# A change to a kernel

A Trainium2 kernel in raw Bass. Each change is traced through the code before it is run; then its result is given, and at the end why.

## The inputs

From the reference program:

~~~python
kernel_name = 'mk_audio_tower_d1_tok_audfeat512_r4_6cce78'
~~~

The reference program's inputs, by name, type and shape:

~~~text
x: float32 [64, 750, 128]
L0_tok_W: float32 [128, 2048]
L0_tok_b: float32 [128]
L0_attn_gamma: float32 [128]
L0_attn_beta: float32 [128]
L0_attn_wq1: float32 [512, 128]
L0_attn_wqd: float32 [512, 3]
L0_attn_wk1: float32 [512, 128]
L0_attn_wkd: float32 [512, 3]
L0_attn_wv1: float32 [512, 128]
L0_attn_wvd: float32 [512, 3]
L0_attn_wout: float32 [128, 512]
L0_ffn_gate_weight: float32 [16, 128]
L0_ffn_w1: float32 [16, 512, 128]
L0_ffn_w2: float32 [16, 128, 512]
~~~

## The kernel

This version passes the check below. Parts that the changes do not touch are left out, as marked.

~~~python
from contextlib import ExitStack
import concourse.bass as bass
from concourse import mybir
F32 = mybir.dt.float32
F32R = mybir.dt.float32r
BF16 = mybir.dt.bfloat16
I32 = mybir.dt.int32
U32 = mybir.dt.uint32
ALU = mybir.AluOpType
ACT = mybir.ActivationFunctionType
AXX = mybir.AxisListType.X
B, T, D = 64, 750, 128
P, S = 16, 8
NT = 93
MR = NT + 1
H, DH = 8, 64
E, F = 16, 512
EPS = 1e-5
GB = 4
NG = B // GB
GM = GB * MR
PIECE = 2 * GM
NPIECE = NG * GB
GT = GB * NT
QB = H * DH // 128
NBLK = 3 * QB
CAP = B * NT + 128
ROWS = E * CAP + 128
NTILE = (2 * B * NT + E * 127) // 128
FB = F // 128
ROUND, QUAD = 12, 4
FULL_AFTER = 11
EARLY = 36
NRE = 24
W1P = E * F // (2 * GB)
ESTRIDE = 32
FIRST = 8
EINV = 0.36787944117144233
C_IOTA, C_BASE, C_TILE, C_BLK, C_REP, C_END = 0, E, 2 * E, 2 * E + 1, 2 * E + 1 + GB, 2 * E + 1 + GB + 128
def build(nc, x, w_tok, b_tok, gamma, beta, wq, wk, wv, cq, ck, cv, w_out, w_gate, w1, w2,
          c_ident, c_bias, c_tri, c_misc, out):
    rows = nc.dram_tensor("expert_rows", [ROWS, D], F32, kind="Internal").ap()
    ctx = ExitStack()
    with ctx:
        def sb(name, shape, dt=F32):
            return ctx.enter_context(nc.sbuf_tensor(name, shape, dt))
        def sem(name):
            return ctx.enter_context(nc.semaphore(name))
        with ExitStack() as phase0:
            first_raw = {q: phase0.enter_context(nc.sbuf_tensor(f"x_first_raw{q}", [D, PIECE], F32)) for q in range(2, FIRST)}
            first_pair = {q: [phase0.enter_context(nc.sbuf_tensor(f"x_first_{part}{q}", [D, PIECE + 2], F32R))
                              for part in ("hi", "lo")] for q in range(2, FIRST)}
        w1s = sb("w1s", [D, E * F])
        mean = sb("mean", [128, FB, E * ESTRIDE])
        rwT = sb("rwT", [128, NG * NT])
        vrow = [sb(f"vrow{u}", [NT, H, DH]) for u in range(2)]
        hn = [sb(f"hn{u}", [NT, GB, D]) for u in range(2)]
        hnT = sb("hnT", [D, GT])
        hot = sb("hot", [NT, 2 * GB, E])
        sel = sb("sel", [NT, 2 * GB, E])
        wsel = sb("wsel", [NT, 2 * GB, E])
        btok = sb("btok", [D, 1])
        gam = sb("gam", [D, 1])
        bet = sb("bet", [D, 1])
        taps = sb("taps", [D, NBLK, 3])
        wout = sb("wout", [128, QB, D])
        wgate = sb("wgate", [D, E])
        ident = sb("ident", [128, 128])
        bias = sb("bias", [NT, 2, GT], BF16)
        ident16 = sb("ident16", [128, 128], BF16)
        tri = sb("tri", [NT, NT], BF16)
        ones16 = sb("ones16", [NT, 128], BF16)
        misc = sb("misc", [128, C_END])
        half = sb("half", [NT, GB])
        einv = sb("einv", [NT, GB])
        zeros = sb("zeros", [128, D])
        tokT = sb("tokT", [D, GT])
        resid = sb("resid", [NT, B * D])
        stat = sb("stat", [NT, GB, 6])
        mv = sb("mv", [NT, GB, 2])
        veps = sb("veps", [NT, GB])
        rstd = sb("rstd", [NT, GB])
        nmean = sb("nmean", [NT, GB])
        shift = sb("shift", [NT, GB])
        xn = sb("xn", [NT, GB, D])
        xnT = sb("xnT", [D, GT])
        qkv = [sb(f"qkv{u}", [128, NBLK, GB, NT]) for u in range(2)]
        early = qkv[1][:].rearrange("p k b n -> p (k b n)")
        bias32, tri32 = early[:NT, 0:2 * GT], early[:NT, 2 * GT:2 * GT + NT]
        early0 = qkv[0][:].rearrange("p k b n -> p (k b n)")
# ... lines 91 to 109 left out
        slot = [sb(f"slot{u}", [NT, 2 * GB], I32) for u in range(2)]
        rw = sb("rw", [NT, GB, ESTRIDE])
        cnt = sb("cnt", [128, E])
        cnti = sb("cnti", [128, E], I32)
        cntt = sb("cntt", [128, E], I32)
        tcol = sb("tcol", [128, 8])
        taili = sb("taili", [1, E], I32)
        cnt_e, fl_e, tend_e, past_e, used_e, ones_e = (sb(f"{name}_e", [128, E]) for name in
                                                       ("cnt", "fl", "tend", "past", "used", "ones"))
        cnti_e, cntt_e = (sb(f"{name}_e", [128, E], I32) for name in ("cnti", "cntt"))
        tcol_e = sb("tcol_e", [128, 8])
        tab_e = sb("tab_e", [1, 2 * 128], I32)
        NR, NX, NO = 6, 4, 2
        DOWN_COLS = 128 // ESTRIDE
        OUT_ROWS = ((0, 80), (80, NT))
        AHEAD = 3
        late = [qkv[u][:].rearrange("p k b n -> p (k b n)") for u in range(2)]
        act = [late[0][:, k * F:(k + 1) * F] for k in range(NX)]
        wtile = [late[0][:, (NX + k) * F:(NX + k + 1) * F] for k in range(NX)]
        part = sb("part", [128, NTILE, FB])
        act_e = act + [late[1][:, k * F:(k + 1) * F] for k in range(3)] + [late[1][:, 2336:2336 + F]]
        NA = len(act_e)
        partT = late[1][:, 512:1024]
        ymix = late[1][:, 2 * GB * D:2 * GB * D + D]
        spare = late[1][:, 3 * GB * D:]
        ysb = spare[:, 1924:1924 + D]
        with ExitStack() as phase1:
            def split_sb(name, shape):
                return tuple(phase1.enter_context(nc.sbuf_tensor(f"{name}_{part}", shape, F32R)) for part in ("hi", "lo"))
            x_hi, x_lo = zip(*(split_sb(f"x{u}", [D, PIECE + 2]) for u in range(2)))
            x_raw = [phase1.enter_context(nc.sbuf_tensor(f"x_raw{u}", [D, PIECE], F32)) for u in range(2)]
            wtok_hi, wtok_lo = split_sb("wtok", [D, GB, 4, D])
            wqkv_hi, wqkv_lo = split_sb("wqkv", [D, NBLK, 128])
            xnT_hi, xnT_lo = zip(*(split_sb(f"xnT{u}", [D, GT]) for u in range(2)))
        xs = [sb(f"xs{k}", [128, D]) for k in range(NR)]
        xsE = [sb(f"xsE{k}", [128, D]) for k in range(NRE)]
        xsQ = [sb(f"xsQ{u}", [D, QUAD * 128]) for u in range(2)]
        xsT = [xsQ[0][:, k * 128:(k + 1) * 128] for k in range(NX)]
        w2s = [sb(f"w2_{j}", [128, E, D]) for j in range(FB)]
        owner = spare[:, 280:280 + E]
        tab = spare[0:1, 500:500 + 2 * 128].bitcast(I32)
        ntl, mine, tend, past, pastt, invc = (spare[:, 400 + k * E:400 + (k + 1) * E] for k in range(6))
        psTP = ctx.enter_context(nc.psum_tensor("psTP", [128, 4, 512], F32))
        psSO = ctx.enter_context(nc.psum_tensor("psSO", [128, 4, 512], F32))
        psTok, psP, psV = psTP[:, 0, :], [psTP[:, 1, :], psTP[:, 2, :]], psTP[:, 3, :]
        psS, psO = psSO[:, 0:2, :], psSO[:, 2:4, :]
        psMix = [psTP, psSO]
        psWout = psO[:NT, 0, 384:512]
        psLate = psP[1][:NT, 384:512]
        psTot = psO[:, 1, 0:E]
        psRT = psV[:, 384:384 + NT]
        psPT = [psO[:NT, 0, 0:GT], psV[:NT, 0:GT]]
        psHn = psO[:, 1, 0:GT]
        psGate = psO[:NT, 1, 384:448]
        psRank = psO[:NT, 1, 448:512]
        idxf = psO[:NT, 1, 384:392].rearrange("p (k b) -> p k b", k=2)
        wden = psO[:NT, 1, 392:396]
        wts = psO[:NT, 1, 396:404].rearrange("p (k b) -> p k b", k=2)
        slotf = psO[:NT, 1, 404:412]
        def sums(t):
            if not isinstance(t, int) or t <= NG:
                return psS[:NT, :, 4 * NT:4 * NT + 4], psS[:NT, :, 4 * NT + 4:4 * NT + 8]
            bank = psTok if t == NG + 1 else psP[0]
            return tuple(bank[:NT, at:at + 8].rearrange("p (a h) -> p a h", a=2) for at in (496, 504))
        psOut = [psX4[:NT, :, :] for psX4 in psMix]
        psX = [psS[:, 0, :], psS[:, 1, :], psV, psTok]
        psUp = [psO[:, 0, :], psO[:, 1, :], psP[0], psP[1]]
        x_in = [sem(f"x_in{u}") for u in range(2)]
        x_first = {k: sem(f"x_first{k}") for k in range(1, FIRST // 2)}
        small_in, attn_w_in, proj_w_in, expert_w_in, zero_tile_out = (
            sem("small_in"), sem("attn_w_in"), sem("proj_w_in"), sem("expert_w_in"), sem("zero_tile_out"))
        tok_w_in = [sem(f"tok_w_in{s}") for s in range(GB)]
        late_w_in = sem("late_w_in")
        wtok_hi_done, wtok_lo_done, wqkv_hi_done, wqkv_lo_done, pads_ready = (
            sem("wtok_hi_done"), sem("wtok_lo_done"), sem("wqkv_hi_done"), sem("wqkv_lo_done"), sem("pads_ready"))
        half_ready = sem("half_ready")
        consts_ready, zeros_ready, taps_ready, bias_cast, rwzero_ready = (
            sem("consts_ready"), sem("zeros_ready"), sem("taps_ready"), sem("bias_cast"), sem("rwzero_ready"))
        x_hi_done, x_lo_done = sem("x_hi_done"), sem("x_lo_done")
        tap_mm, tok_evac, tok_tr, res_evac = sem("tap_mm"), sem("tok_evac"), sem("tok_tr"), sem("res_evac")
# ... lines 190 to 199 left out
        a_evac, out_mm, res_add = sem("a_evac"), sem("out_mm"), sem("res_add")
# ... lines 201 to 214 left out
        dve_step, tcol_ready, table_mm, table_ready, tail_ready, tails_out = (
            sem("dve_step"), sem("tcol_ready"), sem("table_mm"), sem("table_ready"), sem("tail_ready"), sem("tails_out"))
        early_step, early_tcol, early_mm, early_table = (
            sem("early_step"), sem("early_tcol"), sem("early_mm"), sem("early_table"))
        xs_in = [sem(f"xs_in{k}") for k in range(NR)]
        xs_early = [sem(f"xs_early{k}") for k in range(NRE)]
        xs_tr, xs_evac, up_mm, silu_done, sum_mm = (
            sem("xs_tr"), sem("xs_evac"), sem("up_mm"), sem("silu_done"), sem("sum_mm"))
        w_dve_ready, w_act_ready, tile_sum, part_tr, part_evac, mean_ready, down_mm, y_evac, y_rep, ymix_ready = (
            sem("w_dve_ready"), sem("w_act_ready"), sem("tile_sum"), sem("part_tr"), sem("part_evac"), sem("mean_ready"),
            sem("down_mm"), sem("y_evac"), sem("y_rep"), sem("ymix_ready"))
        mean_zero, mix_mm, out_add = sem("mean_zero"), sem("mix_mm"), sem("out_add")
        out_done = [sem(f"out_done{p}") for p in range(2)]
        ACT_PIECES = {(0, 0): (2, 3), (0, 1): (4,), (0, 2): (5,), (0, 3): (6,), (1, 0): (7,), (1, 1): (), (1, 2): ()}
        POOL_PIECES = {**ACT_PIECES, (0, 0): (1, 2), (0, 1): (3, 4)}
        iota = misc[:NT, C_IOTA:C_IOTA + E]
        def heads(psum, width):
            return psum[:NT, :, 0:4 * width].rearrange("p a (h c) -> p a h c", c=width)
        def wait(eng, s, value):
            if isinstance(value, int) and value <= 0:
                return
            eng.wait_ge(s, value)
        passed = sem("passed")
        def raw(q):
            if isinstance(q, int) and 2 <= q < FIRST:
                return first_raw[q][:, :]
            return None
        def x_pair(q, u):
            if isinstance(q, int) and q in first_pair:
                return first_pair[q]
            return x_hi[u], x_lo[u]
        def wait_x(eng, t, s):
            q = t * GB + s
            if isinstance(q, int) and 2 <= q < FIRST:
                eng.wait_ge(x_first[q // 2], 32)
            elif isinstance(q, int) and q < 2:
                eng.wait_ge(x_in[q], 16)
            else:
                eng.wait_ge(x_in[s % 2], t * (16 * GB // 2) + (16 * (s // 2) + 16 - 16 * (FIRST // 2 - 1)))
        def ln_slot(t):
            return 1 if isinstance(t, int) and t <= 2 else 2
        def wait_apart(eng, s, value):
            wait(eng, s, value)
            if not isinstance(value, int):
                eng.sem_inc(passed, 1)
        class Stage:
            def more(self, t, s):
                return not isinstance(t, int) or t * GB + s + 1 < NPIECE
            def __init__(self, on):
                self.tok, self.norm, self.proj, self.attn, self.gate, self.scat = on
                self.last = self.gate
        def stages(t):
            return Stage([0 <= t - k < NG for k in range(6)])
        WARM = 22
        FULL = Stage([True] * 6)
        LOOP_FROM, LOOP_PAIRS = 6, (NG - 8) // 2
        LAST_T = NG + 4
        def run(eng, step):
            for t in range(LOOP_FROM):
                step(t, t % 2, stages(t))
            with eng.Fori(0, LOOP_PAIRS) as r:
                for t in range(LOOP_FROM, LOOP_FROM + 2):
                    step(r * 2 + t, t % 2, FULL)
            for t in range(LOOP_FROM + 2 * LOOP_PAIRS, LAST_T + 1):
                step(t, t % 2, stages(t))
        def fetch_tiles(eng, first):
            eng.wait_ge(table_ready, 1)
            for u in range(2):
                eng.wait_ge(scattered[u], 16 * B)
            eng.wait_ge(zero_tile_out, 16)
            eng.wait_ge(tails_out, 16 * E)
            def fetch(i, k):
                start = eng.value_load(tab[0:1, bass.ds(i, 1)], min_val=0, max_val=E * CAP)
                wait(eng, xs_tr, i - (NR - 1))
                eng.dma_start(xs[k][:, :], rows[bass.ds(start, 128), :]).then_inc(xs_in[k], 16)
            for k in range(first, NR, 2):
                fetch(EARLY + k, k)
            with eng.Fori(EARLY // NR + 1, NTILE // NR) as r:
                for k in range(first, NR, 2):
                    fetch(r * NR + k, k)
        def fetch_early(eng, first, count):
            if first == 0:
                eng.wait_ge(early_table, 1)
                for u in range(2):
                    eng.wait_ge(scattered[u], 16 * 2 * GB * ((FULL_AFTER + 1 - u) // 2))
            for i in range(first, first + count):
                start = eng.value_load(tab_e[0:1, i:i + 1], min_val=0, max_val=E * CAP)
                wait(eng, xs_tr, i - (NRE - 1))
                eng.dma_start(xsE[i % NRE][:, :], rows[bass.ds(start, 128), :]).then_inc(xs_early[i % NRE], 16)
        BY_ACT = (1, 3, 6, 8, 11)
        def copies(k):
            return k % ROUND in BY_ACT
        def run_tiles(eng, body):
            for k in range(ROUND):
                body(EARLY // ROUND, k)
            with eng.Fori(EARLY // ROUND + 1, NTILE // ROUND - 1) as r:
                for k in range(ROUND):
                    body(r, k)
            for k in range(ROUND):
                body(NTILE // ROUND - 1, k)
        def exists(i):
            return not isinstance(i, int) or i < NTILE
        def expert(eng, copy, i, k, done):
            table = tab_e if isinstance(i, int) and i < EARLY else tab
            at = eng.value_load(table[0:1, bass.ds(i + 128, 1)], min_val=0, max_val=(E - 1) * F)
            wait_apart(eng, up_mm, i - (NX - 1))
            copy(wtile[k % NX][:, :], w1s[:, bass.ds(at, F)]).then_inc(done, 1)
        def at(t, s, *slots):
            return isinstance(t, int) and (t - NG, s) in slots
        def late_slot(t, s):
            return at(t, s, (2, 0), (2, 1), (2, 2), (2, 3), (3, 0))
        LAST_QUADS = range(4, EARLY // QUAD)
        TABLE_QUAD = 4
        def copies_early(i):
            return i % ROUND in BY_ACT or 2 * QUAD <= i < 3 * QUAD
        ACT_EARLY = sum(copies_early(i) for i in range(EARLY))
        def tails(eng):
            for e in range(E):
                start = eng.value_load(taili[0:1, e:e + 1], min_val=0, max_val=E * CAP)
                eng.dma_start(rows[bass.ds(start, 128), :], zeros[:, :]).then_inc(tails_out, 16)
        def store(eng, part):
            lo, hi = OUT_ROWS[part]
            for g in range(NG):
                eng.wait_ge(out_add, g + 1)
                eng.dma_start(out[g * GB:(g + 1) * GB, lo:hi, :].rearrange("b t d -> t b d"),
                              resid[lo:hi, g * GB * D:(g + 1) * GB * D].rearrange("t (b d) -> t b d", d=D))\
                    .then_inc(out_done[part], 16)
            eng.wait_ge(out_done[part], 16 * NG)
        block = ctx.enter_context(nc.Block())
        @block.sync
        def _(sp):
            def load(q, u):
                sp.dma_start(x_raw[u][:, :], x[:, bass.ds(q * PIECE, PIECE)]).then_inc(x_in[u], 16)
            for u in range(2):
                load(u, u)
            for q in range(2, 4):
                sp.dma_start(raw(q), x[:, q * PIECE:(q + 1) * PIECE]).then_inc(x_first[q // 2], 16)
            for dst, src in ((btok[:, :], b_tok), (ident[:, :], c_ident), (gam[:, :], gamma), (bet[:, :], beta),
                             (misc[:, :], c_misc)):
                sp.dma_start(dst, src).then_inc(small_in, 16)
            def load_first(q):
                sp.dma_start(raw(q), x[:, q * PIECE:(q + 1) * PIECE]).then_inc(x_first[q // 2], 16)
            load_first(4)
            for dst, src in ((wqkv_raw[:, 0:QB, :], wq), (wqkv_raw[:, QB:2 * QB, :], wk), (wqkv_raw[:, 2 * QB:, :], wv),
                             (taps[:, 0:QB, :], cq), (taps[:, QB:2 * QB, :], ck), (taps[:, 2 * QB:, :], cv)):
                sp.dma_start(dst, src).then_inc(proj_w_in, 16)
            for q in range(5, FIRST):
                load_first(q)
            for q in range(FIRST, FIRST + 2):
                sp.wait_ge(x_lo_done, q - FIRST + 1)
                load(q, q % 2)
            for dst, src in ((bias32[:, :], c_bias), (tri32[:, :], c_tri), (wout[:, :, :], w_out), (wgate[:, :], w_gate)):
                sp.dma_start(dst, src).then_inc(attn_w_in, 16)
            with sp.Fori(FIRST // 2, NPIECE // 2 - 1) as r:
                for u in range(2):
                    sp.wait_ge(x_lo_done, r * 2 + (u + 1))
                    load(r * 2 + (u + 2), u)
            sp.wait_ge(tap_mm, NPIECE)
            sp.dma_start(w2s[0][:, :, :], w2[:, 0, :, :]).then_inc(late_w_in, 16)
            sp.wait_ge(zeros_ready, 1)
            sp.dma_start(rows[E * CAP:ROWS, :], zeros[:, :]).then_inc(zero_tile_out, 16)
            fetch_early(sp, 0, NRE)
            sp.wait_ge(proj_mm, NG * NBLK)
            for j in range(1, FB):
                sp.dma_start(w2s[j][:, :, :], w2[:, j, :, :]).then_inc(late_w_in, 16)
            fetch_early(sp, NRE, EARLY - NRE)
            sp.wait_ge(tail_ready, 1)
            tails(sp)
            fetch_tiles(sp, 0)
            store(sp, 0)
        @block.tensor
        def _(pe):
            def split_product(dst, w_hi, w_lo, x_hi, x_lo, start, stop):
                nc.tensor.matmul(dst, w_hi, x_hi, start=start, stop=False)
                nc.tensor.matmul(dst, w_hi, x_lo, start=False, stop=False)
                return nc.tensor.matmul(dst, w_lo, x_hi, start=False, stop=stop)
            def tok_taps(t, s, first, count):
                if first == 0:
                    pe.wait_ge(x_lo_done, t * GB + (s + 1))
# ... lines 394 to 396 left out
                    if s == 0:
                        wait(pe, tok_evac, t)
                hi, lo = x_pair(t * GB + s, s % 2)
                for j in range(first, first + count):
                    at = (j // 2) * GM + j % 2
# ... lines 402 to 406 left out
            def proj(t, u, f, k):
# ... lines 408 to 417 left out
                split_product(psP[(k + 1) % 2][:, 0:GT], wqkv_hi[:, k, :], wqkv_lo[:, k, :], xnT_hi[u][:, :], xnT_lo[u][:, :],
                              start=True, stop=True).then_inc(proj_mm, 1)
            def weights_ready_early(i):
                by_act = sum(copies_early(q) for q in range(i + 1))
                if copies_early(i):
                    pe.wait_ge(w_act_ready, by_act)
                else:
                    pe.wait_ge(w_dve_ready, i + 1 - by_act)
            def weights_ready(r, k):
                by_act = sum(copies(q) for q in range(k + 1))
                r = r - EARLY // ROUND
                if copies(k):
                    pe.wait_ge(w_act_ready, r * len(BY_ACT) + (ACT_EARLY + by_act))
                else:
                    pe.wait_ge(w_dve_ready, r * (ROUND - len(BY_ACT)) + (EARLY - ACT_EARLY + k + 1 - by_act))
            def turn_quad(q):
                wait(pe, xs_evac, QUAD * q)
                for c in range(QUAD):
                    i = q * QUAD + c
                    pe.wait_ge(xs_early[i % NRE], 16 * (i // NRE + 1))
                    nc.tensor.transpose(psTok[:, c * 128:(c + 1) * 128], xsE[i % NRE][:, :], ident[:, :]).then_inc(xs_tr, 1)
            def up_quad(q, first, count):
                for c in range(first, first + count):
# ... lines 441 to 444 left out
                    if i < 2:
                        pe.wait_ge(conv_done, NG * NBLK)
                        pe.wait_ge(res_add, B - 1)
                    for j in range(FB):
                        mm = nc.tensor.matmul(psP[i % 2][:, j * 128:(j + 1) * 128], wtile[i % NX][:, j * 128:(j + 1) * 128],
# ... lines 450 to 470 left out
            def turn_prob(t, f, s, n):
# ... lines 472 to 474 left out
                else:
                    wait(pe, res_add, n - 1)
                pe.wait_ge(v_evac, n)
                if f.scat and s == 1:
# ... lines 479 to 483 left out
            def turn_values(t, u, f, s, n):
                if s == 0:
                    pe.wait_ge(conv_done, (t - 2) * NBLK)
                wait(pe, p_evac, n * 2)
                for j in range(QB):
                    mm = nc.tensor.transpose(psV[:NT, j * 128:(j + 1) * 128],
                                             qkv[1 - u][:, 2 * QB + j, s, :], ident[:, :])
                mm.then_inc(v_tr, 1)
            def weigh(s, n):
                pe.wait_ge(p_evac, n * 2)
                pe.wait_ge(v_evac, n)
                for hh in range(4):
                    for a in range(2):
                        mm = nc.tensor.matmul(psO[64 * a:64 * a + 64, 0, hh * NT:(hh + 1) * NT],
                                              vrow[(s + 1) % 2][:, 2 * hh + a, :], probT[:, a, hh, :],
                                              start=True, stop=True)
                mm.then_inc(pv_mm, 1)
            pe.wait_ge(zeros_ready, 1)
            def zero_products(dst, count):
                for _ in range(count):
                    nc.tensor.matmul(dst[:, 0:128], zeros[:, :], zeros[:, :], start=True, stop=True)
            zero_products(psV, WARM)
            def out_product(n, dst):
                pe.wait_ge(a_evac, n)
                if dst is psLate:
                    pe.wait_ge(res_add, n - 1)
                for j in range(QB):
                    mm = nc.tensor.matmul(dst, attnT[:, j, :], wout[:, j, :],
                                          start=(j == 0), stop=(j == QB - 1))
                mm.then_inc(out_mm, 1)
# ... lines 514 to 620 left out
            def turn(r, k):
                i = r * ROUND + k
                pe.wait_ge(xs_in[k % NR], (r - EARLY // ROUND) * (16 * ROUND // NR) + (16 * (k // NR) + 16))
                wait(pe, xs_evac, i - (NX - 1))
                nc.tensor.transpose(psX[k % NX][:, 0:128], xs[k % NR][:, :], ident[:, :]).then_inc(xs_tr, 1)
            def up(r, k):
                i = r * ROUND + k
                weights_ready(r, k)
                pe.wait_ge(xs_evac, i + 1)
                wait(pe, silu_done, i - (NX - 1))
                for j in range(FB):
                    mm = nc.tensor.matmul(psUp[k % NX][:, j * 128:(j + 1) * 128], wtile[k % NX][:, j * 128:(j + 1) * 128],
                                          xsT[k % NX][:, :], start=True, stop=True)
                mm.then_inc(up_mm, 1)
            def tile(r, k):
                if exists(r * ROUND + (k + AHEAD)):
                    turn(r, k + AHEAD)
                up(r, k)
            turn_quad(4)
            up_quad(3, 2, 2)
            for q in LAST_QUADS:
# ... lines 642 to 649 left out
                if q == TABLE_QUAD:
                    pe.wait_ge(tcol_ready, 1)
                    pe.wait_ge(rwT_evac, NG)
                    for c in range(2):
                        mm = nc.tensor.matmul(psV[0:1, c * 128:(c + 1) * 128], tcol[:, c:c + 1], ident[:, :],
# ... lines 655 to 665 left out
            for j in range(FB):
                mm = nc.tensor.matmul(psV[:, j * E:(j + 1) * E], partT[:NTILE, j * 128:(j + 1) * 128],
                                      owner[:NTILE, :], start=True, stop=True)
            mm.then_inc(sum_mm, 1)
            pe.wait_ge(mean_ready, 1)
            pe.wait_ge(late_w_in, 16 * FB)
            for q in range(E // DOWN_COLS):
                for j in range(FB):
                    for c in range(DOWN_COLS):
                        e = q * DOWN_COLS + c
                        mm = nc.tensor.matmul(psTok[c * ESTRIDE:(c + 1) * ESTRIDE, 0:D],
                                              mean[:, j, e * ESTRIDE:(e + 1) * ESTRIDE], w2s[j][:, e, :],
                                              start=(q == 0 and j == 0), stop=(q == E // DOWN_COLS - 1 and j == FB - 1))
            mm.then_inc(down_mm, 1)
            pe.wait_ge(y_evac, 1)
            nc.tensor.matmul(psV[:, 128:256], misc[:, C_REP:C_REP + 128], ysb[:, :], start=True,
                             stop=True).then_inc(y_rep, 1)
            pe.wait_ge(ymix_ready, 1)
            def mix(g, u):
                wait(pe, out_add, g - (NO - 1))
                for b in range(GB):
                    mm = nc.tensor.matmul(psOut[u][:, b, 0:D], rwT[b * ESTRIDE:(b + 1) * ESTRIDE, g * NT:(g + 1) * NT],
                                          ymix[b * ESTRIDE:(b + 1) * ESTRIDE, :], start=True, stop=True)
                mm.then_inc(mix_mm, 1)
            for g in range(NG):
                mix(g, g % NO)
        @block.scalar
        def _(ac):
            for s in range(GB):
                ac.dma_start(wtok_raw[:, s, :, :], w_tok[:, s, :, :]).then_inc(tok_w_in[s], 16)
            def high(q, u):
                src = raw(q)
                if src is None:
                    wait(ac, tap_mm, q - 1)
                    src = x_raw[u][:, :]
                nc.scalar.activation(x_pair(q, u)[0][:, 0:PIECE], src, ACT.Copy).then_inc(x_hi_done, 1)
            def tap2(t, u, k):
                wait(ac, proj_mm, (t - 2) * NBLK + (k + 1))
                if k == 0 and isinstance(t, int) and t == 2:
                    ac.wait_ge(taps_ready, 1)
                    ac.wait_ge(wqkv_lo_done, 1)
                nc.scalar.activation(qkv[u][:, k, :, :], psP[(k + 1) % 2][:, 0:GT].rearrange("p (b n) -> p b n", n=NT),
                                     ACT.Copy, scale=taps[:, k, 2:3]).then_inc(tap2_done, 1)
# ... lines 709 to 716 left out
            def normalise(g, rstd, shift, dst, s_shift, s_done):
                wait_apart(ac, s_shift, g + 1)
                for b in range(GB):
                    i = nc.scalar.activation(dst[:, b, :], resid[:, bass.ds(g * (GB * D) + b * D, D)], ACT.Identity,
                                             bias=shift[:, b:b + 1], scale=rstd[:, b:b + 1])
                i.then_inc(s_done, 1)
            def attn_copy(n):
                ac.wait_ge(pv_mm, n)
                wait(ac, out_mm, n - 1)
                nc.scalar.activation(attnT[:, :, :].rearrange("p j n -> p (j n)"), psO[:, 0, 0:GT],
                                     ACT.Copy).then_inc(a_evac, 1)
            def exponentials(t, a):
                den, _ = sums(t)
                for hh in range(4):
                    i = nc.scalar.activation(prob[:, a, hh, :], psS[:NT, a, hh * NT:(hh + 1) * NT], ACT.Exp,
                                             bias=rmin[:, a, hh:hh + 1], scale=-1.0,
                                             accum_out=den[:, a, hh:hh + 1])
                i.then_inc(exp_done, 1)
            def quad_copy(q):
                ac.wait_ge(xs_tr, QUAD * (q + 1))
                wait(ac, up_mm, QUAD * (q - 1))
                nc.scalar.activation(xsQ[q % 2][:, :], psTok[:, :], ACT.Copy).then_inc(xs_evac, QUAD)
            def silu_quad(q, first, count):
                for c in range(first, first + count):
                    i = q * QUAD + c
                    ac.wait_ge(up_mm, i + 1)
                    wait(ac, tile_sum, i - (NA - 1))
                    nc.scalar.activation(act_e[i % NA][:, :], psP[i % 2][:, :], ACT.Silu).then_inc(silu_done, 1)
                    if copies_early(i + NX) if i + NX < EARLY else copies(i + NX):
                        expert(ac, lambda d, w: nc.scalar.activation(d, w, ACT.Copy), i + NX, i + NX, w_act_ready)
            def step(t, u, f):
                for s in range(GB):
# ... lines 749 to 820 left out
                    if at(t, s, (2, 3)):
                        ac.wait_ge(early_table, 1)
                        ac.wait_ge(expert_w_in, 16 * 2 * GB)
                        ac.wait_ge(v_tr, (NG - 1) * GB)
                        ac.wait_ge(s_mm, (NG - 1) * GB)
                    if f.norm and s == 3:
                        wait(ac, xnT_evac, t)
# ... lines 828 to 847 left out
                    if f.scat and s == 0:
                        wait(ac, rwT_tr, t - 4)
                        nc.scalar.activation(rwT[:, bass.ds((t - 5) * NT, NT)], psRT, ACT.Copy).then_inc(rwT_evac, 1)
            run(ac, step)
            def silu(i, k):
                ac.wait_ge(up_mm, i + 1)
                wait(ac, tile_sum, i - (NX - 1))
                nc.scalar.activation(act[k][:, :], psUp[k][:, :], ACT.Silu).then_inc(silu_done, 1)
            def xs_copy(i, k):
                ac.wait_ge(xs_tr, i + 1)
                wait(ac, up_mm, i - (NX - 1))
                nc.scalar.activation(xsT[k][:, :], psX[k][:, 0:128], ACT.Copy).then_inc(xs_evac, 1)
            def tile(r, k):
                i = r * ROUND + k
                if exists(i + AHEAD):
                    xs_copy(i + AHEAD, (k + AHEAD) % NX)
                silu(i, k % NX)
                if exists(i + NX) and copies(k + NX):
                    expert(ac, lambda d, w: nc.scalar.activation(d, w, ACT.Copy), i + NX, k + NX, w_act_ready)
            quad_copy(4)
            silu_quad(3, 2, 2)
            for q in LAST_QUADS:
                if q == LAST_QUADS[-1]:
                    ac.wait_ge(table_ready, 1)
                silu_quad(q, 0, 2)
                if q + 1 in LAST_QUADS:
                    quad_copy(q + 1)
                    silu_quad(q, 2, 2)
            xs_copy(EARLY, 0)
            xs_copy(EARLY + 1, 1)
            silu_quad(LAST_QUADS[-1], 2, 1)
            xs_copy(EARLY + 2, 2)
            silu_quad(LAST_QUADS[-1], 3, 1)
            run_tiles(ac, tile)
            store(ac, 1)
        @block.vector
        def _(dve):
            nc.vector.memset(zeros[:, :], 0.0).then_inc(zeros_ready, 1)
            nc.vector.memset(rw[:, :, :], 0.0).then_inc(rwzero_ready, 1)
            dve.wait_ge(zeros_ready, 1)
            for buf in x_hi + x_lo:
                nc.vector.tensor_copy(buf[:, PIECE:PIECE + 2], zeros[:, 0:2]).then_inc(pads_ready, 1)
            for s in range(GB):
                dve.wait_ge(wtok_hi_done, s + 1)
                nc.vector.tensor_tensor(wtok_lo[:, s, :, :], wtok_raw[:, s, :, :], wtok_hi[:, s, :, :].bitcast(F32),
                                        ALU.subtract).then_inc(wtok_lo_done, 1)
# ... lines 894 to 897 left out
            nc.vector.tensor_copy(base[0][:, :], misc[:, C_BASE:C_BASE + E]).then_inc(consts_ready, 1)
            dve.wait_ge(rwzero_ready, 1)
            dve.wait_ge(consts_ready, 1)
            def conv(t, u, k):
                src = psP[(k + 1) % 2][:, 0:GT].rearrange("p (b n) -> p b n", n=NT)
                dst = qkv[u][:, k, :, :]
                wait(dve, tap2_done, (t - 2) * NBLK + (k + 1))
                nc.vector.scalar_tensor_tensor(dst[:, :, 1:NT], src[:, :, 0:NT - 1], taps[:, k, 1:2], dst[:, :, 1:NT],
                                               ALU.mult, ALU.add).then_inc(tap1_done, 1)
                wait(dve, tap1_done, (t - 2) * NBLK + (k + 1))
                nc.vector.scalar_tensor_tensor(dst[:, :, 2:NT], src[:, :, 0:NT - 2], taps[:, k, 0:1], dst[:, :, 2:NT],
                                               ALU.mult, ALU.add).then_inc(conv_done, 1)
            def residual(n, src):
                dve.wait_ge(out_mm, n)
                res = resid[:, bass.ds((n - 1) * D, D)]
                nc.vector.tensor_tensor(res, src, res, ALU.add).then_inc(res_add, 1)
            def stats(g, stat, mv, s_stat, s_mv):
                for b in range(GB):
                    i = nc.vector.bn_stats(stat[:, b, :], resid[:, bass.ds(g * (GB * D) + b * D, D)])
                i.then_inc(s_stat, 1)
                wait_apart(dve, s_stat, g + 1)
                for b in range(GB):
                    i = nc.vector.bn_aggr(mv[:, b, :], stat[:, b, :])
                i.then_inc(s_mv, 1)
            early = [0]
            def early_link(ins):
                early[0] += 1
                ins.then_inc(early_step, 1)
                dve.wait_ge(early_step, early[0])
            def early_piece(s):
# ... lines 928 to 941 left out
                if s == 2:
# ... lines 943 to 945 left out
                    early_link(nc.vector.tensor_scalar(tcol_e[:, 0:1], tcol_e[:, 3:4], float(CAP), tcol_e[:, 6:7],
                                                       ALU.mult, ALU.add))
                    nc.vector.tensor_scalar(tcol_e[:, 1:2], tcol_e[:, 3:4], float(F), None, ALU.mult).then_inc(early_tcol, 1)
                if s == 3:
                    early_link(nc.vector.tensor_scalar(tcol_e[:, 5:6], tile_no, float(EARLY), None, ALU.is_lt))
# ... lines 951 to 955 left out
            def tile_total(i, src):
                wait_apart(dve, silu_done, i + 1)
                nc.vector.tensor_reduce(part[:, bass.ds(i, 1), :].rearrange("p i j -> p (i j)"),
                                        src[:, :].rearrange("p (j n) -> p j n", n=128), AXX, ALU.add)\
                    .then_inc(tile_sum, 1)
            def first_weights():
                dve.wait_ge(expert_w_in, 16 * 2 * GB)
                dve.wait_ge(v_tr, (NG - 1) * GB)
                for k in range(NX):
                    if not copies_early(k):
                        expert(dve, nc.vector.tensor_copy, k, k, w_dve_ready)
            def sum_quad(q, first=0, count=QUAD):
                for c in range(first, first + count):
                    i = q * QUAD + c
                    tile_total(i, act_e[i % NA])
                    if not (copies_early(i + NX) if i + NX < EARLY else copies(i + NX)):
                        expert(dve, nc.vector.tensor_copy, i + NX, i + NX, w_dve_ready)
            def step(t, u, f):
                for s in range(GB):
# ... lines 975 to 1003 left out
                    if f.gate and s == 1:
                        wait(dve, res_add, (t - 3) * GB)
                        stats(t - 4, stat2, mv2, ln2_stat, ln2_mv)
                    if at(t, s, (3, 1)):
# ... lines 1008 to 1057 left out
            def choose(g):
                wait(dve, topi_done, g + 1)
                nc.vector.tensor_copy(idxf, topi[:, :, 0:2].rearrange("p b k -> p k b")).then_inc(idxf_done, 1)
                wait(dve, idxf_done, g + 1)
                nc.vector.tensor_tensor(hot[:, :, :], iota.unsqueeze(1).broadcast_to([NT, 2 * GB, E]),
                                        idxf.rearrange("p k b -> p (k b)").unsqueeze(2)
                                        .broadcast_to([NT, 2 * GB, E]), ALU.is_equal).then_inc(hot_done, 1)
                wait(dve, hot_done, g + 1)
                with nc.allow_low_precision(reason="sums of zeros and ones"):
                    nc.vector.tensor_reduce(mask[:, :], hot[:, :, :].rearrange("p (k b) e -> p (b e) k", k=2), AXX, ALU.add)\
                        .then_inc(mask_done, 1)
            def rank(g, u):
                wait(dve, rank_mm, g + 1)
                was = base[u]
                nc.vector.tensor_tensor(psRank.rearrange("p (b e) -> p b e", e=E),
                                        psRank.rearrange("p (b e) -> p b e", e=E),
                                        was[:NT, :].unsqueeze(1).broadcast_to([NT, GB, E]), ALU.add)\
                    .then_inc(pos_done, 1)
                nc.vector.tensor_tensor(base[1 - u][:, :], was[:, :], psTot, ALU.add).then_inc(base_done, 1)
            def place(g, u):
                wait(dve, egap_done, g + 1)
                nc.vector.tensor_scalar(wden, egap[:, :], 1.0, None, ALU.add).then_inc(wden_done, 1)
                wait(dve, wden_done, g + 1)
                nc.vector.reciprocal(wts[:, 0, :], wden).then_inc(w0_done, 1)
# ... lines 1082 to 1088 left out
                wait(dve, sel_done, g + 1)
                nc.vector.tensor_reduce(slotf, sel[:, :, :], AXX, ALU.add).then_inc(slotf_done, 1)
                wait(dve, w1_done, g + 1)
                nc.vector.tensor_tensor(wsel[:, :, :], hot[:, :, :],
                                        wts.rearrange("p k b -> p (k b)").unsqueeze(2)
                                        .broadcast_to([NT, 2 * GB, E]), ALU.mult).then_inc(wsel_done, 1)
                wait(dve, slotf_done, g + 1)
                nc.vector.tensor_copy(slot[u][:, :], slotf).then_inc(slot_done, 1)
                wait(dve, wsel_done, g + 1)
                wait(dve, rwT_evac, g)
                nc.vector.tensor_reduce(rw[:, :, 0:E], wsel[:, :, :].rearrange("p (k b) e -> p b e k", k=2), AXX, ALU.add)\
                    .then_inc(rw_done, 1)
                wait(dve, base_done, g + 1)
            run(dve, step)
            steps = [0]
            def link(ins):
                steps[0] += 1
                ins.then_inc(dve_step, 1)
                dve.wait_ge(dve_step, steps[0])
            last = base[NG % 2]
            nc.vector.tensor_copy(taili[:, :], last[0:1, :]).then_inc(tail_ready, 1)
            sum_quad(2, 1, 3)
            link(nc.vector.tensor_tensor(cnt[:, :], last[:, :], misc[:, C_BASE:C_BASE + E], ALU.subtract))
            link(nc.vector.tensor_scalar(cnti[:, :], cnt[:, :], 127.0, None, ALU.add))
            link(nc.vector.tensor_scalar(cntt[:, :], cnti[:, :], 7, None, ALU.arith_shift_right))
            link(nc.vector.tensor_copy(ntl[:, :], cntt[:, :]))
            link(nc.vector.tensor_tensor(ntl[:, :], ntl[:, :], used_e[:, :], ALU.subtract))
            link(nc.vector.tensor_tensor_scan(tend[:, :], ones_e[:, :], ntl[:, :], float(EARLY), ALU.mult, ALU.add))
            link(nc.vector.tensor_scalar(past[:, :], tend[:, :], misc[:, C_TILE:C_TILE + 1], None, ALU.is_le))
            link(nc.vector.tensor_reduce(tcol[:, 3:4], past[:, :], AXX, ALU.add))
            link(nc.vector.tensor_tensor(pastt[:, :], past[:, :], tend[:, :], ALU.mult))
            link(nc.vector.tensor_reduce(tcol[:, 4:5], pastt[:, :], AXX, ALU.max))
# ... lines 1121 to 1132 left out
            link(nc.vector.tensor_scalar(tcol[:, 0:1], tcol[:, 3:4], float(CAP), tcol[:, 6:7], ALU.mult, ALU.add))
            nc.vector.tensor_scalar(invc[:, :], cnt[:, :], 1.0, None, ALU.max).then_inc(tcol_ready, 1)
            dve.wait_ge(tcol_ready, 1)
            link(nc.vector.reciprocal(invc[:, :], invc[:, :]))
# ... lines 1137 to 1140 left out
            for q in range(TABLE_QUAD + 1, EARLY // QUAD):
                sum_quad(q)
                if q == EARLY // QUAD - 2:
                    nc.vector.memset(mean[:, :, :], 0.0).then_inc(mean_zero, 1)
            def tile(r, k):
                i = r * ROUND + k
                tile_total(i, act[k % NX])
                if exists(i + NX) and not copies(k + NX):
                    expert(dve, nc.vector.tensor_copy, i + NX, k + NX, w_dve_ready)
            run_tiles(dve, tile)
            dve.wait_ge(part_tr, 1)
            nc.vector.tensor_copy(partT[:NTILE, :], psTok[:NTILE, :]).then_inc(part_evac, 1)
            dve.wait_ge(sum_mm, 1)
            dve.wait_ge(mean_zero, 1)
            nc.vector.tensor_tensor(mean[:, :, 0:E * ESTRIDE:ESTRIDE + 1], psV[:, 0:FB * E].rearrange("p (j e) -> p j e", e=E),
                                    invc[:, :].unsqueeze(1).broadcast_to([128, FB, E]), ALU.mult)\
                .then_inc(mean_ready, 1)
            dve.wait_ge(down_mm, 1)
            nc.vector.tensor_copy(ysb[:, :], psTok[:, 0:D]).then_inc(y_evac, 1)
            dve.wait_ge(y_rep, 1)
            nc.vector.tensor_copy(ymix[:, :], psV[:, 128:256]).then_inc(ymix_ready, 1)
            for g in range(NG):
                dve.wait_ge(mix_mm, g + 1)
                res = resid[:, g * GB * D:(g + 1) * GB * D]
                res = res.rearrange("t (b d) -> t b d", d=D)
                nc.vector.tensor_tensor(res, psOut[g % NO][:, :, 0:D], res, ALU.add).then_inc(out_add, 1)
        @block.gpsimd
        def _(pool):
            def low(q, u):
                pool.wait_ge(x_hi_done, q + 1)
                src = x_raw[u][:, :] if raw(q) is None else raw(q)
                hi, lo = x_pair(q, u)
                nc.gpsimd.tensor_tensor(lo[:, 0:PIECE], src, hi[:, 0:PIECE].bitcast(F32), ALU.subtract)\
                    .then_inc(x_lo_done, 1)
            def constants():
                pool.wait_ge(small_in, 16 * 5)
                pool.wait_ge(attn_w_in, 16 * 4)
                nc.gpsimd.tensor_copy(bias[:, :, :].rearrange("p a n -> p (a n)"), bias32[:, :]).then_inc(bias_cast, 1)
                nc.gpsimd.tensor_copy(ident16[:, :], ident[:, :]).then_inc(bias_cast, 1)
                nc.gpsimd.tensor_copy(tri[:, :], tri32[:, :]).then_inc(bias_cast, 1)
                nc.gpsimd.memset(ones16[:, :], 1.0).then_inc(bias_cast, 1)
# ... lines 1182 to 1196 left out
            def step(t, u, f):
                for s in range(GB):
# ... lines 1199 to 1238 left out
                    if at(t, s, (3, 3)):
                        pool.wait_ge(gap_done, NG)
                        nc.gpsimd.tensor_tensor(egap[:, :], einv[:, :], gap[:, :], ALU.pow).then_inc(egap_done, 1)
                        scatter(t - 5, u, 5, 3)
            def scatter(g, u, first, count):
                if first == 0:
                    wait_apart(pool, slot_done, g + 1)
                for c in range(first, first + count):
                    nc.gpsimd.indirect_dma_start(
                        rows, bass.IndirectOffsetOnAxis(slot[1 - u][:, c:c + 1], 0), hn[1 - u][:, c % GB, :], None)\
                        .then_inc(scattered[1 - u], 16)
# ... lines 1250 to 1252 left out
def kernel(**inputs):
# ... lines 1254 to 1259 left out
    def w(name):
        return np.asarray(inputs[name])
    def blocks(a):
        return a.T.reshape(D, QB, 128)
    def tapcols(a):
        return a.reshape(QB, 128, 3).transpose(1, 0, 2)
# ... lines 1266 to 1273 left out
    data = {
        "x": padded.reshape(NG, GB, MR, S, D).transpose(4, 0, 3, 1, 2).reshape(D, B * S * MR),
        "w_tok": w("L0_tok_W").reshape(D, D, 2, GB, 2).transpose(1, 3, 4, 2, 0).reshape(D, GB, 4, D),
        "b_tok": w("L0_tok_b").reshape(D, 1),
        "gamma": w("L0_attn_gamma").reshape(D, 1),
        "beta": w("L0_attn_beta").reshape(D, 1),
# ... lines 1280 to 1292 left out
    for name, a in data.items():
        a = np.ascontiguousarray(a)
        arrays[f"in_{name}"] = a
        args.append(nc.dram_tensor(f"in_{name}", a.shape, mybir.dt.from_np(a.dtype), kind="ExternalInput").ap())
    args.append(nc.dram_tensor("out_0", (B, NT, D), F32, kind="ExternalOutput").ap())
# ... lines 1298 to 1301 left out
~~~

## The check

Each version is built for the chip and then run in the instruction-level simulator with its race detector on. The run must end, and the outputs must be finite and agree with the reference within bounds. A version can fail by a data race, a semaphore race, a deadlock, NaN or inf, wrong values, a read of memory that it has not written, or a refusal by the build. The simulator fills memory that was never written with NaN and refuses most reads of bytes that still belong to an earlier tile.

## Change 1, to the kernel above

~~~diff
--- before.py
+++ after.py
@@ -40,6 +40,7 @@
 def build(nc, x, w_tok, b_tok, gamma, beta, wq, wk, wv, cq, ck, cv, w_out, w_gate, w1, w2,
           c_ident, c_bias, c_tri, c_misc, out):
     rows = nc.dram_tensor("expert_rows", [ROWS, D], F32, kind="Internal").ap()
+    parked = nc.dram_tensor("parked", [B, NT, D], F32, kind="Internal").ap()
     ctx = ExitStack()
     with ctx:
         def sb(name, shape, dt=F32):
@@ -75,7 +76,11 @@
         einv = sb("einv", [NT, GB])
         zeros = sb("zeros", [128, D])
         tokT = sb("tokT", [D, GT])
-        resid = sb("resid", [NT, B * D])
+        resid_all = sb("resid", [128, B * D])
+        resid = resid_all[:NT, :]
+        RUN = 3
+        PARTS = NT // RUN
+        resid3 = resid_all[:, 0:NG * RUN * D].rearrange("p (g c) -> p g c", g=NG)
         stat = sb("stat", [NT, GB, 6])
         mv = sb("mv", [NT, GB, 2])
         veps = sb("veps", [NT, GB])
@@ -119,9 +124,8 @@
         cnti_e, cntt_e = (sb(f"{name}_e", [128, E], I32) for name in ("cnti", "cntt"))
         tcol_e = sb("tcol_e", [128, 8])
         tab_e = sb("tab_e", [1, 2 * 128], I32)
-        NR, NX, NO = 6, 4, 2
+        NR, NX, NO = 6, 4, 8
         DOWN_COLS = 128 // ESTRIDE
-        OUT_ROWS = ((0, 80), (80, NT))
         AHEAD = 3
         late = [qkv[u][:].rearrange("p k b n -> p (k b n)") for u in range(2)]
         act = [late[0][:, k * F:(k + 1) * F] for k in range(NX)]
@@ -153,7 +157,6 @@
         psSO = ctx.enter_context(nc.psum_tensor("psSO", [128, 4, 512], F32))
         psTok, psP, psV = psTP[:, 0, :], [psTP[:, 1, :], psTP[:, 2, :]], psTP[:, 3, :]
         psS, psO = psSO[:, 0:2, :], psSO[:, 2:4, :]
-        psMix = [psTP, psSO]
         psWout = psO[:NT, 0, 384:512]
         psLate = psP[1][:NT, 384:512]
         psTot = psO[:, 1, 0:E]
@@ -171,7 +174,7 @@
                 return psS[:NT, :, 4 * NT:4 * NT + 4], psS[:NT, :, 4 * NT + 4:4 * NT + 8]
             bank = psTok if t == NG + 1 else psP[0]
             return tuple(bank[:NT, at:at + 8].rearrange("p (a h) -> p a h", a=2) for at in (496, 504))
-        psOut = [psX4[:NT, :, :] for psX4 in psMix]
+        psOut = [ps4[:, k, 0:RUN * D] for ps4 in (psTP, psSO) for k in range(4)]
         psX = [psS[:, 0, :], psS[:, 1, :], psV, psTok]
         psUp = [psO[:, 0, :], psO[:, 1, :], psP[0], psP[1]]
         x_in = [sem(f"x_in{u}") for u in range(2)]
@@ -224,6 +227,7 @@
             sem("w_dve_ready"), sem("w_act_ready"), sem("tile_sum"), sem("part_tr"), sem("part_evac"), sem("mean_ready"),
             sem("down_mm"), sem("y_evac"), sem("y_rep"), sem("ymix_ready"))
         mean_zero, mix_mm, out_add = sem("mean_zero"), sem("mix_mm"), sem("out_add")
+        parked_out, parked_in = sem("parked_out"), sem("parked_in")
         out_done = [sem(f"out_done{p}") for p in range(2)]
         ACT_PIECES = {(0, 0): (2, 3), (0, 1): (4,), (0, 2): (5,), (0, 3): (6,), (1, 0): (7,), (1, 1): (), (1, 2): ()}
         POOL_PIECES = {**ACT_PIECES, (0, 0): (1, 2), (0, 1): (3, 4)}
@@ -304,12 +308,14 @@
         BY_ACT = (1, 3, 6, 8, 11)
         def copies(k):
             return k % ROUND in BY_ACT
-        def run_tiles(eng, body):
+        def run_tiles(eng, body, last=None):
             for k in range(ROUND):
                 body(EARLY // ROUND, k)
             with eng.Fori(EARLY // ROUND + 1, NTILE // ROUND - 1) as r:
                 for k in range(ROUND):
                     body(r, k)
+            if last:
+                last()
             for k in range(ROUND):
                 body(NTILE // ROUND - 1, k)
         def exists(i):
@@ -333,13 +339,23 @@
                 start = eng.value_load(taili[0:1, e:e + 1], min_val=0, max_val=E * CAP)
                 eng.dma_start(rows[bass.ds(start, 128), :], zeros[:, :]).then_inc(tails_out, 16)
         def store(eng, part):
-            lo, hi = OUT_ROWS[part]
-            for g in range(NG):
-                eng.wait_ge(out_add, g + 1)
-                eng.dma_start(out[g * GB:(g + 1) * GB, lo:hi, :].rearrange("b t d -> t b d"),
-                              resid[lo:hi, g * GB * D:(g + 1) * GB * D].rearrange("t (b d) -> t b d", d=D))\
-                    .then_inc(out_done[part], 16)
+            for g in range(0, NG, 2):
+                eng.wait_ge(out_add, g + 2)
+                for b in (2 * part, 2 * part + 1):
+                    eng.dma_start(by_runs(out, b)[:, g:g + 2, :],
+                                  resid3[b * ESTRIDE:b * ESTRIDE + PARTS, g:g + 2, :]).then_inc(out_done[part], 16)
             eng.wait_ge(out_done[part], 16 * NG)
+        def by_runs(dram, b):
+            return dram.rearrange("(g b) (p r) d -> b p g (r d)", b=GB, r=RUN)[b]
+        def park(eng, g):
+            eng.wait_ge(res_add, (g + GB) * GB)
+            eng.dma_start(parked[g * GB:(g + GB) * GB, :, :].rearrange("n t d -> t n d"),
+                          resid[:, g * GB * D:(g + GB) * GB * D].rearrange("t (n d) -> t n d", d=D))\
+                .then_inc(parked_out, 16)
+        def unpark(eng):
+            eng.wait_ge(parked_out, 16 * (NG // GB))
+            for b in range(GB):
+                eng.dma_start(resid3[b * ESTRIDE:b * ESTRIDE + PARTS, :, :], by_runs(parked, b)).then_inc(parked_in, 16)
         block = ctx.enter_context(nc.Block())
         @block.sync
         def _(sp):
@@ -373,11 +389,14 @@
             sp.dma_start(w2s[0][:, :, :], w2[:, 0, :, :]).then_inc(late_w_in, 16)
             sp.wait_ge(zeros_ready, 1)
             sp.dma_start(rows[E * CAP:ROWS, :], zeros[:, :]).then_inc(zero_tile_out, 16)
+            for g in range(0, NG - GB, GB):
+                park(sp, g)
             fetch_early(sp, 0, NRE)
             sp.wait_ge(proj_mm, NG * NBLK)
             for j in range(1, FB):
                 sp.dma_start(w2s[j][:, :, :], w2[:, j, :, :]).then_inc(late_w_in, 16)
             fetch_early(sp, NRE, EARLY - NRE)
+            park(sp, NG - GB)
             sp.wait_ge(tail_ready, 1)
             tails(sp)
             fetch_tiles(sp, 0)
@@ -683,9 +702,12 @@
             pe.wait_ge(ymix_ready, 1)
             def mix(g, u):
                 wait(pe, out_add, g - (NO - 1))
-                for b in range(GB):
-                    mm = nc.tensor.matmul(psOut[u][:, b, 0:D], rwT[b * ESTRIDE:(b + 1) * ESTRIDE, g * NT:(g + 1) * NT],
-                                          ymix[b * ESTRIDE:(b + 1) * ESTRIDE, :], start=True, stop=True)
+                for r in range(RUN):
+                    for b in range(GB):
+                        rows_b = slice(b * ESTRIDE, (b + 1) * ESTRIDE)
+                        mm = nc.tensor.matmul(psOut[u][b * ESTRIDE:b * ESTRIDE + PARTS, r * D:(r + 1) * D],
+                                              rwT[rows_b, g * NT + r:(g + 1) * NT:RUN],
+                                              ymix[rows_b, :], start=True, stop=True)
                 mm.then_inc(mix_mm, 1)
             for g in range(NG):
                 mix(g, g % NO)
@@ -878,7 +900,7 @@
             silu_quad(LAST_QUADS[-1], 2, 1)
             xs_copy(EARLY + 2, 2)
             silu_quad(LAST_QUADS[-1], 3, 1)
-            run_tiles(ac, tile)
+            run_tiles(ac, tile, lambda: unpark(ac))
             store(ac, 1)
         @block.vector
         def _(dve):
@@ -1159,11 +1181,10 @@
             nc.vector.tensor_copy(ysb[:, :], psTok[:, 0:D]).then_inc(y_evac, 1)
             dve.wait_ge(y_rep, 1)
             nc.vector.tensor_copy(ymix[:, :], psV[:, 128:256]).then_inc(ymix_ready, 1)
+            dve.wait_ge(parked_in, 16 * GB)
             for g in range(NG):
                 dve.wait_ge(mix_mm, g + 1)
-                res = resid[:, g * GB * D:(g + 1) * GB * D]
-                res = res.rearrange("t (b d) -> t b d", d=D)
-                nc.vector.tensor_tensor(res, psOut[g % NO][:, :, 0:D], res, ALU.add).then_inc(out_add, 1)
+                nc.vector.tensor_tensor(resid3[:, g, :], psOut[g % NO], resid3[:, g, :], ALU.add).then_inc(out_add, 1)
         @block.gpsimd
         def _(pool):
             def low(q, u):
~~~

### Trace

1. The diff, hunk by hunk.
   - DRAM tensor `parked` [64, 93, 128] is added.
   - `resid` becomes the first 93 partitions of `resid_all` [128, 8192]. `RUN = 3`, `PARTS = 31`. `resid3` is columns 0:6144 of all 128 partitions, seen as [128, 16, 384].
   - `NO` goes from 2 to 8; `OUT_ROWS` and `psMix` go away.
   - `psOut` becomes eight one-bank views `ps4[:, k, 0:384]`, all 128 partitions.
   - Semaphores `parked_out` and `parked_in` are added.
   - `run_tiles` gains a `last` call between the loop and the last round.
   - `store` is rewritten; `by_runs`, `park` and `unpark` are added.
   - SP calls `park` for g = 0, 4, 8 before `fetch_early`, and g = 12 before `tails`.
   - `mix` writes 31-partition strips of one bank; ACT calls `unpark`.
   - DVE waits for `parked_in` and adds over `resid3[:, g, :]`.

2. Shapes and token order. `rwT[rows_b, g * NT + r:(g + 1) * NT:RUN]` has 31 columns for r = 0, for r = 1 (92 positions, step 3) and for r = 2 (91 positions). Output partition b*32+p, columns r*128.., therefore holds token 3p+r of batch 4g+b. `by_runs` maps "(g b) (p r) d" to p, g, (r d), giving the same token and batch. The run (r d) is contiguous in DRAM, 384 elements. For g = 15, b = 3, p = 30, r = 2 it is batch 63, token 92. The arithmetic agrees.

3. Does `park` copy complete data? g = 0 waits `res_add` >= 16 and copies columns 0:2048, batches 0..15. g = 8 waits 48 and copies batches 32..47. g = 12 waits 64 and copies 48..63. `residual(n, src)` adds one count per batch after writing columns (n-1)*128. Each wait covers exactly its batches, and later code only reads `resid` for the second statistics and normalisation. Complete.

4. Can `park` block SP in a cycle? The third call needs 48 residuals. The following `fetch_early` needs the early table and 11 groups scattered, which come after the attention of those groups, so little new waiting arises. The last call needs 64 residuals, which do not depend on `tails` or `fetch_tiles`. `unpark` waits `parked_out` >= 64, supplied by four DMAs of 16, all issued before `tails`. The ACT tiles before it need `fetch_tiles`, which SP reaches once `park` has issued. No cycle appears.

5. Does `unpark` overwrite `resid` while someone reads it? The four park reads are complete at the full count of 64. The group statistics and normalisations feed `hn`, which feeds the scatters; `fetch_tiles` waits 16*64 on each `scattered[u]` before the late tiles ACT has already consumed. Those tiles carry the order back to every earlier `resid` reader. The read of `parked` follows the same full count, which is the ordering the Trainium skill's DMA page asks for between dependent DMAs. `parked_in` receives 4*16 = 64 and DVE waits for 64.

6. PSUM reuse. g = 0..7 take banks 0..7, and g = 8 waits `out_add` >= 1 before reusing bank 0. g = 15 waits 8, the count after g = 7 is read. The last earlier readers of psTok and psV are DVE copies before `ymix_ready`; the ACT readers precede the sums and `mean_ready`. DVE reads bank g only after `mix_mm` >= g+1, while PE writes other banks. Closed by those waits.

7. Do four row tiles in one bank collide? Row tile b writes only quadrant b, and successive r repeat the same pairing. The Trainium skill's PSUM page reports the measured collision per bank × quadrant, while quoting a stricter AWS sentence that different row tiles cannot access one bank at the same time. The quadrants here are disjoint, and `start=True` clears only written quadrants. This leaves a residual doubt on concurrent row tiles, not a proven fault.

8. Store. Each part issues 8 pairs × 2 DMAs = 16, so `out_done[part]` ends at 256 = 16*NG. A DMA for g, g+1 waits `out_add` >= g+2; at the last, g = 14 waits for 16. Parts 0 and 1 cover b = 0, 1 and b = 2, 3. Every output row is stored once.

9. Who writes all the bytes that the final add reads? The line is `nc.vector.tensor_tensor(resid3[:, g, :], psOut[g % NO], resid3[:, g, :], ALU.add)`. Both inputs name partitions 0..127. `unpark` writes 0..30, 32..62, 64..94 and 96..126. Partitions 31 and 63 hold old `resid` data. For 95 and 127, `resid` reaches only partition 92, and b = 2 and b = 3 stop at 94 and 126. No memset names `resid_all`, a name the diff introduces, so left-out lines cannot use it.

10. Could those bytes have been written under another name? `resid_all` is allocated after the phase0 buffers close. Those take about 6 × (3008 + 2 × 3016) = 54240 bytes per partition. The tensors before it already use w1s 32768, mean 8192, rwT 5952, vrow 4096 and hn 4096, together 55104, so phase0 ends below `resid_all`. Phase1 buffers come later, while `resid_all` is still allocated. Partitions 95 and 127 are therefore never written there.

11. What does PSUM hold on the skipped partitions? `mix` writes no row 31, 63, 95 or 127. Bank 0 was filled by full 128-partition transposes, so the other input at g = 0 is old finite data on those rows. In the psS banks, the printed full-height writes cover columns 0:128 only; the part of `scores` left out might add more. The SBUF operand at partitions 95 and 127 is unwritten regardless, already at g = 0. The result there is not stored, since `store` takes 31 partitions per strip. The read itself happens on every schedule.

12. Weighing. Token mapping, counts, parking order and PSUM reuse all close. The certain flaw is that the first final add reads partitions 95 and 127 of `resid_all`, never written. The output could remain right if only outputs were judged, but a read of unwritten memory is itself a stated failure. The forecast is that read, ahead of the merely possible row-tile conflict.

Verdict before the run: it reads memory that it has not written, or goes out of bounds (chance of passing: 30 in 100).

### Result

The version read memory that it had not written, or went out of bounds.

~~~text
RuntimeError: Attempt to read data for sbuf tensor resid (id: 51) accessed memory that's partially uninitialized
~~~

## Trying a fix

Step 9 found this fault. The tensor `resid` in the message is `resid_all`, whose partitions 95 and 127 no line fills before the 128-partition final add. A repair can give them finite bytes. Step 11's doubt is the same slip in PSUM: `psS` and `psV` likely lack those rows beyond column 128.

~~~diff
--- before.py
+++ after.py
@@ -357,4 +357,6 @@
             for b in range(GB):
                 eng.dma_start(resid3[b * ESTRIDE:b * ESTRIDE + PARTS, :, :], by_runs(parked, b)).then_inc(parked_in, 16)
+                eng.dma_start(resid3[b * ESTRIDE + PARTS:(b + 1) * ESTRIDE, :, :],
+                              by_runs(parked, b)[0:1, :, :]).then_inc(parked_in, 16)
         block = ctx.enter_context(nc.Block())
         @block.sync
@@ -523,4 +525,7 @@
                     nc.tensor.matmul(dst[:, 0:128], zeros[:, :], zeros[:, :], start=True, stop=True)
             zero_products(psV, WARM)
+            for bank in (psV, psS[:, 0, :], psS[:, 1, :]):
+                for r in range(1, RUN):
+                    zero_products(bank[:, r * D:(r + 1) * D], 1)
             def out_product(n, dst):
                 pe.wait_ge(a_evac, n)
@@ -1182,5 +1187,5 @@
             dve.wait_ge(y_rep, 1)
             nc.vector.tensor_copy(ymix[:, :], psV[:, 128:256]).then_inc(ymix_ready, 1)
-            dve.wait_ge(parked_in, 16 * GB)
+            dve.wait_ge(parked_in, 16 * 2 * GB)
             for g in range(NG):
                 dve.wait_ge(mix_mm, g + 1)
~~~

Four more DMAs fill partitions 31, 63, 95 and 127 of `resid3`; the full count is now 8 * 16 = 128. Zero products write columns 128:384 of `psV` and both `psS` banks, whose columns 0:128 get full-height transposes later; the other five banks are filled by full-height products or transposes. The padding rows are never stored. The risks left are a hidden race between `unpark` and old `resid` readers, and the concurrent row tiles. Chance of passing: 77 in 100.

The patched version passed the check.

The run confirms that the patched version passes as a whole; it was not run on a chip. The patch only quiets the check: it puts values without meaning into lanes that `store` skips. It adds four DMAs, of which those for partitions 31 and 63 were not needed, as step 9 says they hold old `resid` data. The zero products rest on a guess at left-out writes to `psS` and `psV`, and no run tested them alone. For columns 128:256 of `psV` the guess was wrong: the printed product into `psV[:, 128:256]` that ends in `.then_inc(y_rep, 1)` fills them on all 128 partitions before the final add, so the zero product there was not needed.

## Why change 1 failed

The rule comes from the check and the message: an elementwise add's read of never-written bytes fails, even where the result computed from them is never stored. In the passing kernel `resid` was [NT, B * D] and the add covered just those 93 written rows. The Trainium skill's VectorE page describes each partition lane as an independent pipeline, so stale bytes there would not reach the stored rows: only the checker objects to this read.

The trace in hindsight. Step 9 decided it, with step 10 ruling out another name for the bytes; both hold.

The first result leaves open step 11's doubt about the PSUM operand, which rested on the left-out part of `scores`, and step 7's doubt about four row tiles in one bank. The patched version does not settle the PSUM doubt either, because it also writes zeros to columns 128:384 of `psV` and both `psS` banks. It still directs four row tiles into four quadrants of one bank; its simulator pass does not settle that on a chip.

To carry over. When a change packs rows into strips with unused partitions between them and widens an elementwise operation over the gaps, list the writer of each gap partition for every operand, even where the result there is never stored.
